# A change to a kernel

A Trainium2 kernel in raw Bass. Each change is traced through the code before it is run; then its result is given, and at the end why.

## The inputs

From the reference program:

~~~python
kernel_name = 'mk_hybrid_d2_jaxref_r8_54d479'
~~~

The reference program's inputs, by name, type and shape:

~~~text
L0_attn_a_x: float32 [4, 1024, 128]
L0_attn_a_qkv_w: float32 [128, 384]
L0_attn_a_qkv_b: float32 [384]
L0_attn_a_proj_w: float32 [128, 128]
L0_attn_a_proj_b: float32 [128]
L0_attn_b_W_A: float32 [128, 128]
L0_attn_b_W_B: float32 [128, 128]
L0_attn_b_W_C: float32 [128, 128]
L0_ffn_Wr: float32 [128, 32]
L0_ffn_br: float32 [32]
L0_ffn_Wg_s: float32 [128, 64]
L0_ffn_bg_s: float32 [64]
L0_ffn_Wu_s: float32 [128, 64]
L0_ffn_bu_s: float32 [64]
L0_ffn_Wd_s: float32 [64, 128]
L0_ffn_bd_s: float32 [128]
L0_ffn_Wg: float32 [32, 128, 64]
L0_ffn_bg: float32 [32, 64]
L0_ffn_Wu: float32 [32, 128, 64]
L0_ffn_bu: float32 [32, 64]
L0_ffn_Wd: float32 [32, 64, 128]
L0_ffn_bd: float32 [32, 128]
L1_attn_a_norm_scale: float32 [128]
L1_attn_a_in_w: float32 [128, 512]
L1_attn_a_in_b: float32 [512]
L1_attn_a_conv_w: float32 [4, 256]
L1_attn_a_conv_b: float32 [256]
L1_attn_a_xproj_w: float32 [256, 96]
L1_attn_a_dt_w: float32 [64, 256]
L1_attn_a_dt_b: float32 [256]
L1_attn_a_A_log: float32 [256, 16]
L1_attn_a_D: float32 [256]
L1_attn_a_out_w: float32 [256, 128]
L1_attn_a_out_b: float32 [128]
L1_attn_b_Wq: float32 [128, 64]
L1_attn_b_Wk: float32 [128, 64]
L1_attn_b_Wv: float32 [128, 128]
L1_attn_b_Wo: float32 [128, 128]
L1_attn_b_Wi: float32 [128, 8]
L1_attn_b_bi: float32 [8]
L1_attn_b_Wf: float32 [128, 8]
L1_attn_b_bf: float32 [8]
L1_attn_b_outnorm_w: float32 [8, 16]
L1_attn_b_Wdown: float32 [128, 128]
L1_ffn_gate_w: float32 [8, 128]
L1_ffn_w1: float32 [8, 128, 128]
L1_ffn_w2: float32 [8, 128, 128]
L1_ffn_w3: float32 [8, 128, 128]
L1_ffn_w1s: float32 [1, 128, 128]
L1_ffn_w2s: float32 [1, 128, 128]
L1_ffn_w3s: float32 [1, 128, 128]
~~~

## The kernel

This version passes the check below. Parts that the changes do not touch are left out, as marked.

~~~python
import concourse.bass as bass
from concourse import mybir
from contextlib import ExitStack
FP32 = mybir.dt.float32
FP32R = mybir.dt.float32r
BF16 = mybir.dt.bfloat16
ALU = mybir.AluOpType
ACT = mybir.ActivationFunctionType
AX = mybir.AxisListType
P = 128
NB, NT, C = 4, 1024, 128
SPB = NT // P
TILES = NB * SPB
SUP = 4
NSUP = TILES // SUP
W = SUP * P
# ... lines 17 to 22 left out
SSM_N, SSM_R, SSM_K = 16, 64, 4
# ... lines 24 to 31 left out
def build(nc, A, out, order=ORDER):
    ctx = ExitStack()
    with ctx:
        def sem(name):
            return ctx.enter_context(nc.semaphore(name))
        def sb(name, shape, dt=FP32, where=ctx):
            return where.enter_context(nc.sbuf_tensor(name, shape, dt))
        X = sb("X", [P, TILES, C])
        ident = sb("ident", [P, P])
        identb = sb("identb", [P, P], BF16)
        settle_cell = sb("settle_cell", [P, 1])
        ln_stats = sb("ln_stats", [P, SUP, 6])
        ln_mv = sb("ln_mv", [P, SUP, 2])
# ... lines 45 to 50 stand in the diff
        sel1 = sb("sel1", [3 * E1, E1, P], BF16)
        gate1_w = sb("gate1_w", [P, E1])
        sel0 = sb("sel0", [3 * E0, PAIRS, P], BF16)
# ... lines 54 to 61 left out
        lin_qkv_b = sb("lin_qkv_b", [P, 3 * C])
        lin_proj_w = sb("lin_proj_w", [P, C])
        lin_proj_b = sb("lin_proj_b", [P, C])
# ... lines 65 to 71 stand in the diff
        ssm_A_log = sb("ssm_A_log", [P, 2, SSM_N])
        ssm_norm = sb("ssm_norm", [P, 1])
        ssm_in_b = sb("ssm_in_b", [P, 4])
        ssm_conv_w = sb("ssm_conv_w", [P, 2, SSM_K])
        ssm_conv_b = sb("ssm_conv_b", [P, 2])
        ssm_dt_b = sb("ssm_dt_b", [P, 2])
        ssm_D = sb("ssm_D", [P, 2])
# ... lines 79 to 97 left out
        for blk in range(2):
# ... lines 99 to 133 left out
        rnn = {n: sb("rnn_" + n, shape, FP32, inner) for n, shape in (
            ("u", [P, 3]), ("v", [P, 3]), ("raw", [P, 3]), ("sq", [P, 3]), ("norm", [P, 3]), ("norm1", [P, 3]), ("inv", [P, 3]),
            ("isig", [P, 3]), ("ones", [P, P]), ("wT", [P, 3, P]), ("CT", [P, P]), ("xT", [P, 2, W]), ("U", [P, NB, SPB, P]),
            ("carry", [P, NB, P + 1]), ("L", [P, 10, P]), ("R", [P, 13, P]), ("G", [P, SPB, P]))}
        inner.close()
        region.close()
# ... lines 140 to 151 stand in the diff
            ("brows", [2, P], FP32), ("bcols", [P, 2], FP32), ("if_pad", [P, 2, 32], FP32), ("qk_pad", [P, 2, 2, P], FP32),
            ("ones", [P, P], BF16), ("indf", [P, MH], FP32), ("ind", [P, MH], BF16), ("head", [P, MH], FP32), ("heads", [P, 2, P], FP32), ("blocks", [P, 4], FP32),
            ("causal", [P, P], BF16), ("later", [P, 2], FP32), ("restart", [P, NT], FP32),
            ("xT", [P, NB * NT], FP32), ("gate", [P, NB * NT], FP32),
            ("i", [P, NT], FP32), ("f", [P, NT], FP32), ("e", [P, NT], FP32), ("u", [P, NT], FP32), ("l", [P, NT], FP32),
            ("m", [P, NT], FP32),
            ("part", [P, NT], BF16), ("a3", [P, NT], BF16), ("b3", [P, NT], BF16), ("mprev", [P, CHUNKS], FP32),
# ... lines 159 to 184 left out
        ln_rstd_done = sem("ln_rstd_done")
        xn_ready = sem("xn_ready")
        xn_turned = sem("xn_turned")
# ... lines 188 to 202 left out
        p_turned, p_wT, p_vec, p_raw, p_sq, p_sum, p_norm, p_sigma, p_scaled = (
            sem("p_" + n) for n in (
# ... lines 205 to 208 left out
                "norm",
                "sigma",
                "scaled"))
        r_bx, r_u, r_step, r_stepped, r_pow, r_power, r_jump, r_carried, r_out, r_add = (
            sem("r_" + n) for n in (
                "bx", "u",
                "step", "stepped",
# ... lines 216 to 226 stand in the diff
             "soft",
             "delta", "du",
             "bb", "bc",
             "bs",
             "da",
             "dbu",
# ... lines 233 to 239 stand in the diff
         g_c, g_oT, g_oTused, g_o, g_um, g_t, g_T, g_state, g_post, g_sq, g_pow, g_y, g_down, g_add) = (sem("g_" + n) for n in (
             "const",
             "ind",
             "pconst",
             "bias",
# ... lines 245 to 288 left out
        def setup_pool(e):
# ... lines 290 to 308 left out
            e.sem_inc(consts_ready, 1)
        def setup_scalar(e):
            e.wait_ge(st_loaded, 16 * 12)
            for k in range(3):
                nc.scalar.activation(f0_hi[:, k, :, :], st0[:, k, :, :], ACT.Copy).then_inc(hi_split, 1)
                kk = I0 if k == 2 else P
                nn = P if k == 2 else I0
                nc.scalar.activation(f0s_hi[0:kk, k, 0:nn], st0s[0:kk, k, 0:nn], ACT.Copy).then_inc(hi_split, 1)
            for k in range(3):
                nc.scalar.activation(f1_hi[:, k, :, :], st1[:, k, :, :], ACT.Copy).then_inc(hi_split, 1)
            e.wait_ge(loaded, 16 * n_loads[0])
            nc.scalar.activation(bd_parts[:, 0, :], bd_raw[:, :], ACT.Copy).then_inc(bd_step, 1)
        def setup_vector(e):
            for k in range(3):
                e.wait_ge(hi_split, 2 * k + 1)
                nc.vector.tensor_tensor(f0_lo[:, k, :, :], st0[:, k, :, :], f0_hi[:, k, :, :].bitcast(FP32),
                                        ALU.subtract).then_inc(lo_split, 1)
# ... lines 326 to 328 left out
                nc.vector.tensor_tensor(f0s_lo[0:kk, k, 0:nn], st0s[0:kk, k, 0:nn], f0s_hi[0:kk, k, 0:nn].bitcast(FP32),
                                        ALU.subtract).then_inc(lo_split, 1)
            for k in range(3):
                e.wait_ge(hi_split, 7 + k)
                nc.vector.tensor_tensor(f1_lo[:, k, :, :], st1[:, k, :, :], f1_hi[:, k, :, :].bitcast(FP32),
                                        ALU.subtract).then_inc(lo_split, 1)
            e.wait_ge(bd_step, 1)
            nc.vector.tensor_tensor(bd_rest[:, :], bd_raw[:, :], bd_parts[:, 0, :], ALU.subtract).then_inc(bd_step, 1)
# ... lines 337 to 339 left out
            nc.vector.tensor_tensor(bd_parts[:, 2, :], bd_rest[:, :], bd_parts[:, 1, :], ALU.subtract).then_inc(bd_step, 1)
# ... lines 341 to 356 left out
        def load_more(e):
            load(e, lin_qkv_w[:, :], A["L0_attn_a_qkv_w"])
            load(e, lin_qkv_b[:, :], row(A["L0_attn_a_qkv_b"]).to_broadcast([P, 3 * C]))
            load(e, lin_proj_w[:, :], A["L0_attn_a_proj_w"])
            load(e, lin_proj_b[:, :], row(A["L0_attn_a_proj_b"]).to_broadcast([P, C]))
            for k, n in enumerate("ABC"):
                load(e, rnn_w[:, k, :], A["L0_attn_b_W_" + n])
            a = "L1_attn_a_"
# ... lines 365 to 371 stand in the diff
            load(e, ssm_out_b[:, :], row(A[a + "out_b"]).to_broadcast([P, C]))
            a2 = "L1_attn_b_"
            for k, n in enumerate(("Wq", "Wk")):
# ... lines 375 to 378 left out
            for k, n in enumerate("if"):
                load(e, ml_if_w[:, k, :], A[a2 + "W" + n])
                load(e, ml_if_b[k:k + 1, :], row(A[a2 + "b" + n]))
            load(e, ml_norm_w[:, :], A[a2 + "outnorm_w"].rearrange("(a h) d -> a (h d)", a=1).to_broadcast([P, C]))
            load(e, ml_down_w[:, :], A[a2 + "Wdown"])
            load(e, ssm_A_log[:, :, :], A[a + "A_log"].rearrange("(k p) n -> p k n", p=P))
        def more_consts(step):
# ... lines 386 to 392 stand in the diff
            e.wait_ge(ln_stats_done, n + 1)
            settle(e)
            for k in range(SUP):
# ... lines 396 to 401 stand in the diff
            nc.gpsimd.tensor_tensor(ln_rstd[:, :], ln_var[:, :], minus_half[:, 0:SUP], ALU.pow).then_inc(ln_rstd_done, 1)
        def ln_vector_norm(e, n, i):
            e.wait_ge(ln_rstd_done, n + 1)
            e.wait_ge(xn_turned, n)
            for k in range(SUP):
                last = nc.vector.tensor_scalar(xn[:, k, :], X[:, bass.ds(i * SUP + k, 1), :], ln_mv[:, k, 0:1],
                                               ln_rstd[:, k:k + 1], ALU.subtract, ALU.mult)
            last.then_inc(xn_ready, 1)
        def ln_tensor(e, n, bank):
            e.wait_ge(xn_ready, n + 1)
            for k in range(SUP):
                last = nc.tensor.transpose(bank[:, k * P:(k + 1) * P], xn[:, k, :], ident[:, :])
            last.then_inc(xn_turned, 1)
# ... lines 415 to 454 left out
        GB, UB, WB, YB, MISC = banks[0:2], banks[2:4], banks[4:6], banks[6], banks[7]
# ... lines 456 to 519 left out
        def mlp_vector(e, m, ln0):
            D = mlp
            def prep(par, j, st):
# ... lines 523 to 527 left out
                elif st == 2:
# ... lines 529 to 533 left out
                    nc.vector.tensor_tensor(D["xl"][:, par, :], D["xT"][:, :], D["xh"][:, par, :].bitcast(FP32),
                                            ALU.subtract).then_inc(m_xs, 1)
                elif st in (4, 5):
# ... lines 537 to 541 left out
                    def split(w, rest, w3, E):
# ... lines 543 to 596 left out
                    nc.vector.tensor_tensor(D["gs"][:, b, :], GB[b][:, :], D["wb"][:, b, :], ALU.mult).then_inc(m_gs, 1)
            def front(par, j, q, mm, rr):
# ... lines 599 to 604 left out
                if m.kind == 0:
                    ins = nc.vector.scalar_tensor_tensor(dst, UB[b][0:K, :], bu_sb[0:K, q:q + 1], D["sil"][0:K, b, :],
                                                         ALU.add, ALU.mult)
                else:
                    ins = nc.vector.tensor_tensor(dst, UB[b][:, :], D["sil"][:, b, :], ALU.mult)
# ... lines 610 to 619 left out
            def finish(j, st):
                if st:
                    e.wait_ge(m_yt, j + (m.sup0 + 1))
                    at = bass.ds(j * SUP, SUP)
                    nc.vector.tensor_tensor(X[:, at, :], X[:, at, :], MISC[:, :].rearrange("p (k c) -> p k c", k=SUP),
                                            ALU.add).then_inc(m_xadd, 1)
# ... lines 626 to 631 left out
        def mlp_scalar(e, m, ln0):
            D = mlp
            def prep(par, j, st):
# ... lines 635 to 640 left out
                elif st == 3:
# ... lines 642 to 645 left out
                    if m.kind == 0:
                        nc.scalar.activation(D["aff"][0:E0, :], MISC[0:E0, :], ACT.Sigmoid,
                                             bias=router0_b[:, :]).then_inc(m_aff, 1)
# ... lines 649 to 670 left out
            def front(par, j, q, mm, rr):
                b, K, routed = (par * m.slots + q) % 2, m.width(q), q < m.routed
                if m.kind == 0:
                    e.wait_ge(m_gate, mm + 1)
                    ins = nc.scalar.activation(D["sil"][0:K, b, :], GB[b][0:K, :], ACT.Silu, bias=bg_sb[0:K, q:q + 1])
                elif routed:
                    e.wait_ge(m_gs, rr + (1 - m.spared))
                    ins = nc.scalar.activation(D["sil"][:, b, :], D["gs"][:, b, :], ACT.Silu)
                else:
                    e.wait_ge(m_gate, mm + 1)
                    ins = nc.scalar.activation(D["sil"][:, b, :], GB[b][:, :], ACT.Silu)
# ... lines 682 to 686 left out
            def finish(j, st):
                if st == 0:
                    e.wait_ge(m_down, (j + 1) * m.slots + (m.slot0 + CREDIT))
                    e.wait_ge(m_yt, j + m.sup0)
                    nc.scalar.activation(D["yT"][:, :], YB[:, :], ACT.Copy).then_inc(m_yT, 1)
# ... lines 692 to 704 left out
        def mlp_tensor(e, m, ln0):
            D = mlp
            E = E0 if m.kind == 0 else E1
# ... lines 708 to 771 left out
            def finish(j, st):
                if st:
                    e.wait_ge(m_yT, j + (m.sup0 + 1))
                    ready = 3 if m.kind == 1 and st == 1 else 2
                    e.wait_ge(m_wT, min(j + ready, NSUP) + m.sup0 if isinstance(j, int) else j + (m.sup0 + ready))
                    e.wait_ge(m_xadd, j + m.sup0)
                    for k in range(SUP):
                        last = nc.tensor.transpose(MISC[:, k * P:(k + 1) * P], D["yT"][:, k * P:(k + 1) * P], ident[:, :])
                    last.then_inc(m_yt, 1)
# ... lines 781 to 926 left out
                        lambda: nc.vector.tensor_scalar(D["norm1"][:, :], D["norm"][:, :], 1e-12, None, ALU.add),
# ... lines 928 to 947 left out
        def spectral_scalar(e, stage):
# ... lines 949 to 951 left out
            def half(n):
# ... lines 953 to 955 left out
                nc.scalar.activation(D["norm"][:, :], PW[1][:, 0:3], ACT.Sqrt).then_inc(p_norm, 1)
# ... lines 957 to 979 left out
        def rnn_vector(e, ln0):
# ... lines 981 to 990 left out
            for s in range(1, SPB):
                e.wait_ge(r_step, s)
                nc.vector.tensor_tensor(U[:, :, s, :], U[:, :, s, :], banks[3][:, :].rearrange("p (b j) -> p b j", b=NB),
                                        ALU.add).then_inc(r_stepped, 1)
            e.wait_ge(r_stepped, SPB - 1)
            nc.vector.tensor_copy(D["carry"][:, :, 1:P + 1], U[:, :, SPB - 1, :]).then_inc(r_carried, 1)
            for n in range(7):
# ... lines 998 to 1001 left out
                nc.vector.tensor_tensor(D["carry"][:, :, 1 + d:P + 1], D["carry"][:, :, 1 + d:P + 1],
                                        banks[3 + n % 2][:, 0:NB * (P - d)].rearrange("p (b j) -> p b j", b=NB),
                                        ALU.add).then_inc(r_carried, 1)
            for i in range(NSUP):
                e.wait_ge(r_out, i + 1)
                at = slice(i * SUP, (i + 1) * SUP)
                nc.vector.tensor_tensor(X[:, at, :], X[:, at, :], banks[5 + i % 2][:, :].rearrange("p (k c) -> p k c", k=SUP),
                                        ALU.add).then_inc(r_add, 1)
# ... lines 1010 to 1014 left out
        def rnn_scalar(e, ln0):
            D = rnn
            def stage(s, i, b, par):
                if s == 1:
                    e.wait_ge(xn_turned, i + (ln0 + 1))
                    e.wait_ge(r_bx, i - 1 if not isinstance(i, int) else max(i - 1, 0))
                    nc.scalar.activation(D["xT"][:, par, :], banks[0][:, :], ACT.Copy).then_inc(xT_ready, 1)
                elif s == 2:
                    e.wait_ge(r_bx, i + 1)
                    nc.scalar.activation(D["U"][:, :, :, :].rearrange("p b s j -> p (b s j)")[:, bass.ds(i * W, W)], banks[1 + par][:, :], ACT.Copy).then_inc(r_u, 1)
            spectral_scalar(e, stage)
            for n, (kind, k, _, _) in enumerate(RECIPES):
                e.wait_ge(r_pow, n + 1)
                dst = {"L": lambda: D["L"][:, LI[k], :], "R": lambda: D["R"][:, RI[k], :], "G": lambda: D["G"][:, k, :]}[kind]()
                nc.scalar.activation(dst, POWER_BANKS[n % 4][:, 0:P], ACT.Copy).then_inc(r_power, 1)
# ... lines 1030 to 1087 left out
                        nc.tensor.matmul(dst, U[:, b, s, :], D["CT"][:, :], start=True, stop=False)
                        last = nc.tensor.matmul(dst, carry[:, b, 0:P], D["G"][:, s + 1, :], start=False, stop=True)
                last.then_inc(r_out, 1)
# ... lines 1091 to 1103 stand in the diff
            def prepare(half, b, at, what):
                prep(what, b, half, at + PRODUCTS.get(what, 0))
            for piece in HALF0:
# ... lines 1107 to 1110 left out
            def body(b, is_first, last):
                for q in range(2 * SSM_N):
                    for ahead, piece in ((2, far), (1, front)) if lane == 2 else ((1, front), (2, far)):
                        if not (last and q + ahead >= 2 * SSM_N):
# ... lines 1115 to 1121 stand in the diff
                            prepare(1, b, b * 22 + 12, piece[0])
                    if not last:
                        for piece in HALF0:
                            if piece[lane] + SSM_N == q:
# ... lines 1126 to 1138 stand in the diff
        def ssm_vector(e, ln0):
            D = ssm
            def prep(what, b, half, at):
# ... lines 1142 to 1179 stand in the diff
                                                   ALU.subtract, ALU.subtract).then_inc(s_delta, 1)
# ... lines 1181 to 1222 stand in the diff
                    e.wait_ge(s_out, b * 2 + k + 1)
                    at = bass.ds(b * SPB + k * SUP, SUP)
# ... lines 1225 to 1233 stand in the diff
            ssm_order(e.Fori, 1, prep, nothing, nothing, back, finish, result)
        def evac_number(b, half, k):
            return 2 + k if started(b, half) else (b * 22 + (12 + k) if half else (b - 1) * 22 + (24 + k))
        def ssm_pool(e, ln0):
# ... lines 1238 to 1248 stand in the diff
                    nc.gpsimd.tensor_tensor(X[:, at, :], X[:, at, :], ssm_out_b[:, None, :].to_broadcast([P, SPB, C]),
                                            ALU.add).then_inc(s_pb, 1)
            def front(b, half, n):
                c = b * 2 + half
# ... lines 1253 to 1266 stand in the diff
            D = ssm
# ... lines 1268 to 1274 stand in the diff
                    nc.scalar.activation(D["xT"][:, :].rearrange("p (j s) -> p s j", s=SPB)[:, u * SUP:(u + 1) * SUP, :],
                                         PROD[u][:, :].rearrange("p (s j) -> p s j", s=SUP), ACT.Copy,
                                         scale=ssm_norm[:, :]).then_inc(s_evac, 1)
                elif what[0] == "h":
                    k = int(what[1])
                    if k == 0 and half == 1:
                        e.wait_ge(s_evac, at - 9)
                        nc.scalar.activation(D["hp"][:, 1, :, 0:SSM_K - 1], D["hp"][:, 0, :, W:W + SSM_K - 1], ACT.Copy)
                    ready(at)
                    nc.scalar.activation(D["hp"][:, half, k, SSM_K - 1:], PROD[k][:, :], ACT.Identity,
                                         bias=ssm_in_b[:, k:k + 1]).then_inc(s_evac, 1)
                elif what[0] == "g":
# ... lines 1287 to 1293 stand in the diff
                    ready(at)
                    nc.scalar.activation(D["cv"][:, half, k, :], PROD[k][:, :], ACT.Identity, bias=ssm_conv_b[:, k:k + 1]).then_inc(s_evac, 1)
                elif what == "silu":
                    e.wait_ge(s_evac, evac_number(b, half, 5) + 1)
                    nc.scalar.activation(D["cv"][:, half, :, :], D["cv"][:, half, :, :], ACT.Silu).then_inc(s_silu, 1)
                    nc.scalar.activation(D["gs"][:, half, :, :], D["gs"][:, half, :, :], ACT.Silu).then_inc(s_silu, 1)
                elif what == "ts":
                    ready(at)
# ... lines 1302 to 1309 stand in the diff
                    e.wait_ge(s_delta, c * 3)
                    nc.scalar.activation(D["zb"][:, k, :], PROD[k][:, :], ACT.Identity, bias=ssm_dt_b[:, k:k + 1]).then_inc(s_evac, 1)
                elif what == "soft":
                    e.wait_ge(s_evac, evac_number(b, half, 9) + 1)
                    for step, (dst, src, fn, scale, bias) in enumerate((
                            ("ez", "zb", ACT.Abs, 1.0, 0.0), ("ez", "ez", ACT.Exp, -1.0, 0.0),
                            ("uz", "ez", ACT.Identity, 1.0, 1.0), ("lz", "uz", ACT.Ln, 1.0, 0.0))):
                        for k in range(2):
                            if step:
                                e.wait_ge(s_soft, c * 8 + (2 * step - 1 + k))
                            nc.scalar.activation(D[dst][:, k, :], D[src][:, k, :], fn, scale=scale, bias=bias).then_inc(s_soft, 1)
# ... lines 1321 to 1327 stand in the diff
                if n == 0:
                    e.wait_ge(s_delta, c * 3 + 3)
                for blk in range(2):
                    u = c * UNITS + (2 * n + blk)
                    e.wait_ge(s_scan, u + (1 + RING - DA_RING))
                    nc.scalar.activation(DABANK[blk][:, :], D["delta"][:, half, blk, :], ACT.Exp,
                                         scale=D["negA"][:, blk, n:n + 1]).then_inc(s_da, 1)
            nc.scalar.preload_act_table(ACT.Ln)
            nc.scalar.activation(D["negA"][:, :, :], ssm_A_log[:, :, :], ACT.Exp).then_inc(s_const, 1)
            e.wait_ge(s_const, 7)
            ssm_order(e.Fori, 3, prep, far, front, nothing, nothing, nothing)
            e.sem_inc(xT_ready, NSUP)
        def ssm_tensor(e, ln0):
            D = ssm
            def free(b, half, k):
# ... lines 1343 to 1348 stand in the diff
                if k is None:
                    return
                if k < 0:
                    u = int(what[-1])
                    if not started(b, half):
                        e.wait_ge(s_evac, (b - 1) * 22 + (22 + u) - 1)
                    ln_tensor_to(e, b * 2 + u + ln0, PROD[u])
                    return
                free(b, half, k)
                xT = D["xT"][:, half * W:(half + 1) * W]
                if what[0] in "hg":
                    blk = int(what[1])
                    at_w = blk + (2 if what[0] == "g" else 0)
                    if what == "h0":
                        e.wait_ge(s_evac, evac_number(b, half, 0))
                    last = nc.tensor.matmul(PROD[blk][:, :], ssm_in_w[:, at_w * P:(at_w + 1) * P], xT, start=True, stop=True)
                elif what[0] == "c":
                    blk = int(what[1])
                    e.wait_ge(s_evac, evac_number(b, half, 1) + 1)
                    for tap in range(SSM_K):
                        last = nc.tensor.matmul(PROD[blk][:, :], D["diag"][:, blk, tap, :], D["hp"][:, half, blk, tap:tap + W],
                                                start=(tap == 0), stop=(tap == SSM_K - 1))
                elif what == "ts":
                    e.wait_ge(s_silu, c * 2 + 1)
                    for blk in range(2):
                        last = nc.tensor.matmul(PROD[0][0:SSM_R, :], ssm_xproj[:, blk, 0:SSM_R], D["cv"][:, half, blk, :],
# ... lines 1375 to 1381 stand in the diff
                    e.wait_ge(s_evac, evac_number(b, half, 6) + 1)
                    last = nc.tensor.matmul(PROD[blk][:, :], ssm_dt_w[:, blk * P:(blk + 1) * P], D["ts"][:, :], start=True, stop=True)
                last.then_inc(s_prod, 1)
            def ln_tensor_to(e, n, bank):
                e.wait_ge(xn_ready, n + 1)
                for k in range(SUP):
                    last = nc.tensor.transpose(bank[:, k * P:(k + 1) * P], xn[:, k, :], ident[:, :])
                last.then_inc(xn_turned, 1)
                e.sem_inc(s_prod, 1)
# ... lines 1391 to 1414 stand in the diff
                        s = k * SUP + t
                        for blk in range(2):
                            ins = nc.tensor.matmul(PROD[k][:, t * C:(t + 1) * C],
                                                   D["yb"][:, blk, :].rearrange("p (j s) -> p s j", s=SPB)[:, s, :],
                                                   ssm_out_w[:, blk, :], start=(blk == 0), stop=(blk == 1))
                    ins.then_inc(s_out, 1)
            e.wait_ge(s_const, 7)
# ... lines 1422 to 1453 left out
        def ml_vector(e, ln0):
# ... lines 1455 to 1468 left out
            nc.vector.tensor_copy(
                D["brows"][:, :].rearrange("p (b r h) -> p b r h", b=NB, h=MH)[:, :, 0:3, :],
                ml_if_b[:, None, None, :].to_broadcast([2, NB, 3, MH])).then_inc(g_const, 1)
# ... lines 1472 to 1476 left out
            nc.vector.reduce_sum(D["blocks"][:, :], ident[:, :].rearrange("p (h d) -> p h d", d=32), AX.X).then_inc(g_const, 1)
# ... lines 1478 to 1480 left out
            nc.vector.tensor_copy(D["heads"][:, :, :].rearrange("p g (h d) -> p (g h) d", d=32),
                                  D["head"][:, :, None].to_broadcast([P, MH, 32])).then_inc(g_ind, 1)
# ... lines 1483 to 1499 left out
            V.scalar_tensor_tensor(r["e"], r["u"], 1.0, r["e"], ALU.subtract, ALU.subtract).then_inc(g_rows, 1)
            e.wait_ge(g_rows, 11)
            V.scalar_tensor_tensor(r["l"], r["f"], 0.0, r["l"], ALU.min, ALU.subtract).then_inc(g_rows, 1)
            e.wait_ge(g_rows, 12)
            V.tensor_tensor(r["l"], r["l"], r["e"], ALU.add).then_inc(g_rows, 1)
            e.wait_ge(g_rows, 13)
            V.tensor_tensor_scan(r["L"], D["restart"][:, :], r["l"], 0.0, ALU.mult, ALU.add).then_inc(g_rows, 1)
            e.wait_ge(g_rows, 14)
            V.tensor_tensor_scan(r["m"], r["l"], r["i"], FAR, ALU.add, ALU.max).then_inc(g_rows, 1)
# ... lines 1509 to 1511 left out
            V.tensor_tensor(r["b"], r["L"], r["m"], ALU.subtract).then_inc(g_rows, 1)
            e.wait_ge(g_rows, 16)
            V.tensor_tensor(chunks(r["i"]), chunks(r["a"]), chunks(r["b"])[:, :, P - 1:P].to_broadcast([P, CHUNKS, P]), ALU.add)
            V.tensor_tensor(chunks(r["f"]), chunks(r["b"]), D["mprev"][:, :, None].to_broadcast([P, CHUNKS, P]),
                            ALU.add).then_inc(g_rows, 1)
            e.wait_ge(g_rows, 20)
            at = 20
            for x, parts in (("a", "a3"), ("b", "b3")):
                for k in range(2):
# ... lines 1521 to 1523 left out
                    V.scalar_tensor_tensor(r[parts] if k else r[x], r["part"], D["later"][:, k:k + 1], r[x], ALU.mult,
                                           ALU.add).then_inc(g_rows, 1)
# ... lines 1526 to 1537 left out
            def pre(c, par, k):
                if k == 0:
# ... lines 1540 to 1543 left out
                    V.tensor_copy(D["xc"][:, par, :].rearrange("p (b t) -> p b t", b=NB),
                                  D["xT"][:, :].rearrange("p (b t) -> p b t", b=NB)[:, :, bass.ds(c * P, P)]).then_inc(g_xc, 1)
# ... lines 1546 to 1578 left out
            def post(c, par, piece):
# ... lines 1580 to 1582 left out
                def steps(at, *todo):
# ... lines 1584 to 1667 left out
        def ml_scalar(e, ln0):
# ... lines 1669 to 1682 left out
            for k, name in ((1, "f"), (0, "i")):
                for half in range(2):
                    n += 1
                    e.wait_ge(g_gate, n)
                    nc.scalar.activation(D[name][:, half * W:(half + 1) * W], banks[n - 1][:, :], ACT.Tanh, scale=1.0 / GATE_CAP,
                                         bias=D["bcols"][:, k:k + 1]).then_inc(g_rows, 1)
# ... lines 1689 to 1870 left out
        def _(e):
# ... lines 1872 to 1874 left out
            for b in range(NB):
                e.dma_start(out[b].rearrange("(j s) c -> j s c", s=SPB), X[:, b * SPB:(b + 1) * SPB, :]).then_inc(stored, 16)
            e.wait_ge(stored, 16 * NB)
        @block.vector
        def _(e):
            for s in (m_upused, m_h, g_c, g_T):
                e.sem_inc(s, CREDIT)
            e.sem_inc(g_state, NB)
            e.sem_inc(s_scan, RING)
            run(e, "vector")
        @block.scalar
        def _(e):
            for s in (m_silu, m_wbs):
                e.sem_inc(s, CREDIT)
            e.sem_inc(s_da, RING)
            run(e, "scalar")
# ... lines 1891 to 1897 stand in the diff
            e.sem_inc(m_down, CREDIT)
            e.sem_inc(g_o, CREDIT)
            e.sem_inc(s_acc, RING)
# ... lines 1901 to 1917 left out
~~~

## The check

Each version is built for the chip and then run in the instruction-level simulator with its race detector on. The run must end, and the outputs must be finite and agree with the reference within bounds. A version can fail by a data race, a semaphore race, a deadlock, NaN or inf, wrong values, a read of memory that it has not written, or a refusal by the build. The simulator fills memory that was never written with NaN and refuses most reads of bytes that still belong to an earlier tile.

## Change 1, to the kernel above

~~~diff
--- before.py
+++ after.py
@@ -45,6 +45,8 @@
         ln_var = sb("ln_var", [P, SUP])
         ln_rstd = sb("ln_rstd", [P, SUP])
         minus_half = sb("minus_half", [P, P])
+        ln_nm = sb("ln_nm", [P, SUP])
+        ln_nb = sb("ln_nb", [P, SUP])
         xn = sb("xn", [P, SUP, C])
         f1_hi = sb("f1_hi", [P, 3, SLOTS1, P], FP32R)
         f1_lo = sb("f1_lo", [P, 3, SLOTS1, P], FP32R)
@@ -65,7 +67,7 @@
         rnn_w = sb("rnn_w", [P, 3, P])
         ssm_in_w = sb("ssm_in_w", [P, 4 * P])
         ssm_xproj = sb("ssm_xproj", [P, 2, SSM_R])
-        ssm_xbc = sb("ssm_xbc", [P, 2, 96])
+        ssm_xbc = sb("ssm_xbc", [P, 2, 64])
         ssm_dt_w = sb("ssm_dt_w", [SSM_R, 2 * P])
         ssm_out_w = sb("ssm_out_w", [P, 2, C])
         ssm_out_b = sb("ssm_out_b", [P, C])
@@ -140,12 +142,12 @@
         region = ExitStack()
         ssm = {n: sb("ssm_" + n, shape, dt, region) for n, shape, dt in (
             ("ms", [P, SUP], FP32), ("ms2", [P, SUP], FP32), ("xT", [P, NT], FP32), ("hp", [P, 2, 2, W + SSM_K - 1], FP32),
-            ("gs", [P, 2, 2, W], FP32), ("cv", [P, 2, 2, W], FP32), ("ts", [SSM_R, W], FP32), ("v0", [96, W], FP32),
-            ("r", [96, W], FP32), ("bc", [96, 2, W], BF16), ("zb", [P, 2, W], FP32), ("ez", [P, 2, W], FP32), ("uz", [P, 2, W], FP32), ("lz", [P, 2, W], FP32),
+            ("gs", [P, 2, 2, W], FP32), ("cv", [P, 2, 2, W], FP32), ("ts", [SSM_R, W], FP32),
+            ("bc", [64, 2, W], FP32R), ("zb", [P, 2, W], FP32), ("ez", [P, 2, W], FP32), ("uz", [P, 2, W], FP32), ("lz", [P, 2, W], FP32),
             ("delta", [P, 2, 2, W], FP32), ("du", [P, 2, 2, W], FP32), ("negA", [P, 2, SSM_N], FP32),
-            ("last", [P, 2 * SSM_N], FP32), ("bs", [P, 2, W], FP32), ("dbu", [P, 4, W], FP32),
-            ("st", [P, 4, W], FP32), ("sc", [P, 4, W], FP32), ("y2", [P, 2, W], FP32), ("yb", [P, 2, NT], FP32),
-            ("sel1", [96, 32], FP32), ("sel", [96, 32, P], BF16), ("diag", [P, 2, SSM_K, P], FP32))}
+            ("last", [P, SSM_N, 2], FP32), ("eps", [P, SUP], FP32), ("bs", [P, 2, W], FP32), ("dbu", [P, 2, 2, W], FP32),
+            ("st", [P, 2, 2, W], FP32), ("sc", [P, 2, 2, W], FP32), ("yb", [P, 2, NT], FP32),
+            ("sel1", [64, 32], FP32), ("sel", [64, 32, P], FP32R), ("diag", [P, 2, SSM_K, P], FP32), ("diagD", [P, 2, P], FP32))}
         region.close()
         region = ExitStack()
         ml = {n: sb("ml_" + n, shape, dt, region) for n, shape, dt in (
@@ -216,11 +218,11 @@
                 "pow", "power",
                 "jump", "carried",
                 "out", "add"))
-        (s_const, s_diag, s_rms, s_rpow, s_prod, s_evac, s_silu, s_split, s_soft, s_delta, s_du, s_bb, s_bc, s_bs, s_da, s_dbu, s_scan,
-         s_mult, s_acc, s_y, s_y3, s_out, s_oadd, s_pb) = (sem("s_" + n) for n in (
+        (s_const, s_diag, s_rms, s_rpow, s_nb, s_prod, s_evac, s_silu, s_split, s_soft, s_delta, s_du, s_bb, s_bc, s_bs, s_da, s_dbu, s_scan,
+         s_mult, s_acc, s_y, s_out, s_oadd, s_pb) = (sem("s_" + n) for n in (
              "const",
              "diag",
-             "rms", "rpow",
+             "rms", "rpow", "nb",
              "prod", "evac",
              "silu",
              "split",
@@ -233,7 +235,7 @@
              "scan",
              "mult",
              "acc",
-             "y", "y3",
+             "y",
              "out", "oadd",
              "pb"))
         (g_const, g_ind, g_pconst, g_bias, g_open, g_opened, g_gate, g_rows, g_turn, g_xc, g_bm, g_b0, g_b0used, g_vk, g_vkused, g_kw, g_e, g_D, g_s,
@@ -365,7 +367,7 @@
             load(e, ssm_in_w[:, :], A[a + "in_w"])
             xw = A[a + "xproj_w"].rearrange("(k p) n -> p k n", p=P)
             load(e, ssm_xproj[:, :, :], xw[:, :, 0:SSM_R])
-            for j in range(3):
+            for j in range(2):
                 load(e, ssm_xbc[:, :, 32 * j:32 * (j + 1)], xw[:, :, SSM_R:SSM_R + 32])
             load(e, ssm_dt_w[:, :], A[a + "dt_w"])
             load(e, ssm_out_w[:, :, :], A[a + "out_w"].rearrange("(k p) n -> p k n", p=P))
@@ -386,7 +388,7 @@
             pass
         def settle(e):
             nc.vector.memset(settle_cell[:, :], 0.0)
-        def ln_vector_stats(e, n, i):
+        def ln_vector_stats(e, n, i, negate=False):
             for k in range(SUP):
                 last = nc.vector.bn_stats(ln_stats[:, k, :], X[:, bass.ds(i * SUP + k, 1), :])
             last.then_inc(ln_stats_done, 1)
@@ -396,6 +398,8 @@
                 last = nc.vector.bn_aggr(ln_mv[:, k, :], ln_stats[:, k, :])
             last.then_inc(ln_mv_done, 1)
             e.wait_ge(ln_mv_done, n + 1)
+            if negate:
+                nc.vector.tensor_scalar(ln_nm[:, :], ln_mv[:, :, 0], -1.0, None, ALU.mult)
             nc.vector.tensor_scalar(ln_var[:, :], ln_mv[:, :, 1], LN_EPS, None, ALU.add).then_inc(ln_var_done, 1)
         def ln_pool(e, n):
             e.wait_ge(ln_var_done, n + 1)
@@ -1091,13 +1095,13 @@
         YBANK, BBANK, CBANK, DABANK, PROD = banks[0:2], banks[2], banks[3], banks[4:6], banks[6:8]
         UNITS, RING, DA_RING = 2 * SSM_N, 4, 2
         HALF1 = [("bias", 0, 0, 0), ("h0", 0, 0, 1), ("h1", 0, 0, 1), ("g0", 0, 3, 4), ("g1", 0, 3, 4), ("c0", 0, 5, 6), ("c1", 0, 6, 7),
-                 ("silu", 0, 0, 8), ("ts", 0, 9, 10), ("bc", 0, 10, 11), ("split", 12, 0, 0), ("dt0", 0, 11, 12),
-                 ("dt1", 0, 12, 13), ("soft", 0, 0, 13), ("delta", 14, 0, 0)]
-        HALF0 = [("stats0", -6, 0, 0), ("rms0", -5, 0, 0), ("norm0", -4, -3, -2), ("stats1", -3, 0, 0), ("rms1", -2, 0, 0),
-                 ("norm1", -1, 0, 1), ("h0", 0, 2, 3), ("h1", 0, 2, 3), ("g0", 0, 4, 5), ("g1", 0, 4, 5), ("c0", 0, 6, 7),
-                 ("c1", 0, 7, 8), ("silu", 0, 0, 9), ("ts", 0, 10, 11), ("bc", 0, 11, 12), ("split", 13, 0, 0),
-                 ("dt0", 0, 12, 13), ("dt1", 0, 13, 13), ("soft", 0, 0, 13), ("delta", 14, 0, 0)]
-        RESULT_AT = 2
+                 ("silu", 0, 0, 8), ("ts", 0, 9, 10), ("bc", 0, 10, 11), ("split", 11, 0, 0), ("dt0", 0, 11, 12),
+                 ("dt1", 0, 12, 12), ("soft", 0, 0, 12), ("delta", 13, 0, 0)]
+        HALF0 = [("stats0", -8, 0, 0), ("xn0", 0, 0, -6), ("norm0", 0, -4, -3), ("stats1", -5, 0, 0), ("xn1", 0, 0, -3),
+                 ("norm1", 0, -2, -1), ("h0", 0, 0, 1), ("h1", 0, 0, 1), ("g0", 0, 3, 4), ("g1", 0, 3, 4), ("c0", 0, 5, 6),
+                 ("c1", 0, 6, 7), ("silu", 0, 0, 8), ("ts", 0, 9, 10), ("bc", 0, 10, 11), ("split", 11, 0, 0),
+                 ("dt0", 0, 11, 12), ("dt1", 0, 12, 12), ("soft", 0, 0, 12), ("delta", 13, 0, 0)]
+        RESULT_AT = {1: 3, 2: 2, 3: 2}
         PRODUCTS = {"norm0": -2, "norm1": -1, "h0": 0, "h1": 1, "g0": 2, "g1": 3, "c0": 4, "c1": 5, "ts": 6, "bc": 7,
                     "dt0": 8, "dt1": 9}
         def ssm_order(fori, lane, prep, far, front, back, finish, result):
@@ -1115,7 +1119,7 @@
                             piece(b + (q + ahead) // (2 * SSM_N), (q + ahead) // SSM_N % 2, (q + ahead) % SSM_N)
                     if lane != 2:
                         back(b, q // SSM_N, q % SSM_N)
-                    if q == RESULT_AT and not is_first:
+                    if q == RESULT_AT[lane] and not is_first:
                         result(b - 1, False)
                     for piece in HALF1:
                         if piece[lane] == q:
@@ -1126,13 +1130,11 @@
                                 prepare(0, b + 1, b * 22 + 24, piece[0])
                     if lane == 2:
                         back(b, q // SSM_N, q % SSM_N)
-                    if q == SSM_N - 1:
-                        finish(b, 0)
-                finish(b, 1)
             body(0, True, False)
             with fori(0, NB - 2) as it:
                 body(it + 1, False, False)
             body(NB - 1, False, True)
+            finish(NB - 1, 1)
             result(NB - 1, True)
         def started(b, half):
             return isinstance(b, int) and b == 0 and half == 0
@@ -1142,38 +1144,16 @@
                 c = b * 2 + half
                 if what[:-1] == "stats":
                     i = b * 2 + int(what[-1])
-                    ln_vector_stats(e, i + ln0, i)
-                elif what[:-1] == "rms":
-                    i = b * 2 + int(what[-1])
-                    e.wait_ge(ln_rstd_done, i + (ln0 + 1))
-                    nc.vector.tensor_tensor(D["ms"][:, :], ln_rstd[:, :], ln_rstd[:, :], ALU.mult).then_inc(s_rms, 1)
-                    e.wait_ge(s_rms, i * 4 + 1)
-                    nc.vector.tensor_tensor(D["ms"][:, :], D["ms"][:, :], ln_mv[:, :, 1], ALU.mult).then_inc(s_rms, 1)
-                    e.wait_ge(s_rms, i * 4 + 2)
-                    nc.vector.tensor_scalar(D["ms"][:, :], D["ms"][:, :], 1e-6, None, ALU.add).then_inc(s_rms, 1)
-                elif what[:-1] == "norm":
-                    i = b * 2 + int(what[-1])
-                    e.wait_ge(s_rpow, i + 1)
-                    nc.vector.tensor_tensor(ln_rstd[:, :], ln_rstd[:, :], D["ms2"][:, :], ALU.mult).then_inc(s_rms, 1)
-                    e.wait_ge(s_rms, i * 4 + 4)
-                    ln_vector_norm(e, i + ln0, i)
+                    e.wait_ge(s_nb, i)
+                    ln_vector_stats(e, i + ln0, i, negate=True)
                 elif what == "split":
-                    if not started(b, half):
-                        e.wait_ge(s_bc, (c - 1) * SSM_N)
                     e.wait_ge(s_evac, evac_number(b, half, 7) + 1)
-                    bc, v0, r = D["bc"][:, half, :], D["v0"], D["r"]
-                    steps = (lambda: nc.vector.tensor_copy(bc[0:96], v0[0:96, :]),
-                             lambda: nc.vector.tensor_tensor(r[:, :], v0[:, :], bc[0:96], ALU.subtract),
-                             lambda: [nc.vector.tensor_copy(bc[32 * j:32 * (j + 1)], r[32 * j:32 * (j + 1), :]) for j in (1, 2)][-1],
-                             lambda: nc.vector.tensor_tensor(bc[64:96], r[64:96, :], bc[64:96], ALU.subtract))
-                    for k, ins in enumerate(steps):
-                        if k:
-                            e.wait_ge(s_split, c * 4 + k)
-                        ins().then_inc(s_split, 1)
+                    lo = D["bc"][32:64, half, :]
+                    nc.vector.tensor_tensor(lo, PROD[1][32:64, :], lo.bitcast(FP32), ALU.subtract).then_inc(s_split, 1)
                 elif what == "delta":
                     if not started(b, half):
                         e.wait_ge(s_da, (c - 1) * UNITS + RING)
-                        e.wait_ge(s_dbu, (c - 1) * UNITS + RING)
+                        e.wait_ge(s_dbu, (c - 1) * SSM_N + 2)
                     delta = D["delta"][:, half, :, :]
                     e.wait_ge(s_soft, c * 8 + 6)
                     nc.vector.scalar_tensor_tensor(D["ez"][:, :, :], D["uz"][:, :, :], 1.0, D["ez"][:, :, :],
@@ -1181,42 +1161,34 @@
                     e.wait_ge(s_soft, c * 8 + 8)
                     nc.vector.scalar_tensor_tensor(delta, D["zb"][:, :, :], 0.0, D["lz"][:, :, :], ALU.max,
                                                    ALU.add).then_inc(s_delta, 1)
-                    e.wait_ge(s_delta, c * 3 + 2)
-                    nc.vector.tensor_tensor(delta, delta, D["ez"][:, :, :], ALU.subtract).then_inc(s_delta, 1)
-                    e.wait_ge(s_delta, c * 3 + 3)
-                    nc.vector.tensor_tensor(D["du"][:, half, :, :], D["delta"][:, half, :, :], D["cv"][:, half, :, :],
-                                            ALU.mult).then_inc(s_du, 1)
             def back(b, half, n):
-                c = b * 2 + half
+                c, k = b * 2 + half, n % 2
+                e.wait_ge(s_dbu, c * SSM_N + (n + 3))
                 for blk in range(2):
                     u = c * UNITS + (2 * n + blk)
-                    ring = (2 * n + blk) % RING
                     e.wait_ge(s_da, u + (RING + 1))
-                    e.wait_ge(s_dbu, u + (RING + 1))
-                    last = D["last"][:, 2 * n + blk:2 * n + blk + 1]
-                    nc.vector.tensor_tensor_scan(D["st"][:, ring, :], DABANK[blk][:, :], D["dbu"][:, ring, :],
-                                                 last if half else 0.0, ALU.mult, ALU.add).then_inc(s_scan, 1)
-                for blk in range(2):
-                    u = c * UNITS + (2 * n + blk)
-                    ring = (2 * n + blk) % RING
-                    e.wait_ge(s_scan, u + (RING + 1))
-                    if half == 0:
-                        nc.vector.tensor_copy(D["last"][:, 2 * n + blk:2 * n + blk + 1], D["st"][:, ring, W - 1:W])
-                    if blk == 0:
-                        e.wait_ge(s_bc, c * SSM_N + (n + 1))
-                    e.wait_ge(s_acc, u + 1)
-                    nc.vector.tensor_tensor(D["sc"][:, ring, :], D["st"][:, ring, :], CBANK[:, :], ALU.mult).then_inc(s_mult, 1)
+                    nc.vector.tensor_tensor_scan(D["st"][:, k, blk, :], DABANK[blk][:, :], D["dbu"][:, k, blk, :],
+                                                 D["last"][:, n, blk:blk + 1] if half else 0.0, ALU.mult,
+                                                 ALU.add).then_inc(s_scan, 1)
+                if n == 0 and half:
+                    finish(b, 0)
+                elif n == 0 and not started(b, half):
+                    finish(b - 1, 1)
+                e.wait_ge(s_scan, c * UNITS + (2 * n + 2 + RING))
+                if half == 0:
+                    nc.vector.tensor_copy(D["last"][:, n, :], D["st"][:, k, :, W - 1])
+                e.wait_ge(s_bc, c * SSM_N + (n + 1))
+                e.wait_ge(s_acc, c * UNITS + (2 * n + 2))
+                nc.vector.tensor_tensor(D["sc"][:, k, :, :], D["st"][:, k, :, :], CBANK[:, None, :].to_broadcast([P, 2, W]),
+                                        ALU.mult).then_inc(s_mult, 1)
             def finish(b, half):
                 c = b * 2 + half
                 e.wait_ge(s_acc, (c + 1) * UNITS + RING)
                 if not first(b):
                     e.wait_ge(s_out, b * 2)
                 for blk in range(2):
-                    nc.vector.scalar_tensor_tensor(D["y2"][:, blk, :], D["cv"][:, half, blk, :], ssm_D[:, blk:blk + 1],
-                                                   YBANK[blk][:, :], ALU.mult, ALU.add).then_inc(s_y, 1)
-                e.wait_ge(s_y, c * 2 + 2)
-                nc.vector.tensor_tensor(D["yb"][:, :, half * W:(half + 1) * W], D["y2"][:, :, :], D["gs"][:, half, :, :],
-                                        ALU.mult).then_inc(s_y3, 1)
+                    nc.vector.tensor_tensor(D["yb"][:, blk, half * W:(half + 1) * W], YBANK[blk][:, :], D["gs"][:, half, blk, :],
+                                            ALU.mult).then_inc(s_y, 1)
             def result(b, last):
                 e.wait_ge(s_pb, b + 1)
                 for k in range(2):
@@ -1225,9 +1197,9 @@
                     nc.vector.tensor_tensor(X[:, at, :], X[:, at, :], PROD[k][:, :].rearrange("p (k c) -> p k c", k=SUP),
                                             ALU.add).then_inc(s_oadd, 1)
             nc.vector.memset(D["hp"][:, 0, :, 0:SSM_K - 1], 0.0)
-            nc.vector.reduce_sum(D["sel1"][:, :], ident[0:96, 0:96].rearrange("p (j m) -> p m j", j=3), AX.X).then_inc(s_diag, 1)
+            nc.vector.reduce_sum(D["sel1"][:, :], ident[0:64, 0:64].rearrange("p (j m) -> p m j", j=2), AX.X).then_inc(s_diag, 1)
             e.wait_ge(s_diag, 1)
-            nc.vector.tensor_copy(D["sel"][:, :, :], D["sel1"][:, :, None].to_broadcast([96, 32, P])).then_inc(s_const, 1)
+            nc.vector.tensor_copy(D["sel"][:, :, :], D["sel1"][:, :, None].to_broadcast([64, 32, P])).then_inc(s_const, 1)
             e.wait_ge(s_const, 6)
             nc.vector.tensor_scalar(D["negA"][:, :, :], D["negA"][:, :, :], -1.0, None, ALU.mult).then_inc(s_const, 1)
             e.wait_ge(s_const, 7)
@@ -1238,11 +1210,29 @@
             D = ssm
             def prep(what, b, half, at):
                 i = b * 2 + int(what[-1]) if what[-1] in "01" else None
+                c = b * 2 + half
                 if what[:-1] == "stats":
+                    e.wait_ge(xn_ready, i + ln0)
                     ln_pool(e, i + ln0)
-                elif what[:-1] == "rms":
+                    ms, ms2 = D["ms"][:, :], D["ms2"][:, :]
+                    e.wait_ge(ln_rstd_done, i + (ln0 + 1))
+                    nc.gpsimd.tensor_tensor(ms, ln_rstd[:, :], ln_rstd[:, :], ALU.mult).then_inc(s_rms, 1)
+                    e.wait_ge(s_rms, i * 4 + 1)
+                    nc.gpsimd.tensor_tensor(ms, ms, ln_mv[:, :, 1], ALU.mult).then_inc(s_rms, 1)
+                    e.wait_ge(s_rms, i * 4 + 2)
+                    nc.gpsimd.tensor_tensor(ms, ms, D["eps"][:, :], ALU.add).then_inc(s_rms, 1)
                     e.wait_ge(s_rms, i * 4 + 3)
-                    nc.gpsimd.tensor_tensor(D["ms2"][:, :], D["ms"][:, :], minus_half[:, 0:SUP], ALU.pow).then_inc(s_rpow, 1)
+                    nc.gpsimd.tensor_tensor(ms2, ms, minus_half[:, 0:SUP], ALU.pow).then_inc(s_rpow, 1)
+                    e.wait_ge(s_rpow, i + 1)
+                    nc.gpsimd.tensor_tensor(ln_rstd[:, :], ln_rstd[:, :], ms2, ALU.mult).then_inc(s_rms, 1)
+                    e.wait_ge(s_rms, i * 4 + 4)
+                    nc.gpsimd.tensor_tensor(ln_nb[:, :], ln_nm[:, :], ln_rstd[:, :], ALU.mult).then_inc(s_nb, 1)
+                elif what == "delta":
+                    delta = D["delta"][:, half, :, :]
+                    e.wait_ge(s_delta, c * 3 + 2)
+                    nc.gpsimd.tensor_tensor(delta, delta, D["ez"][:, :, :], ALU.subtract).then_inc(s_delta, 1)
+                    e.wait_ge(s_delta, c * 3 + 3)
+                    nc.gpsimd.tensor_tensor(D["du"][:, half, :, :], delta, D["cv"][:, half, :, :], ALU.mult).then_inc(s_du, 1)
                 elif what == "bias":
                     e.wait_ge(xn_ready, b * 2 + (ln0 + 2))
                     at = bass.ds(b * SPB, SPB)
@@ -1253,14 +1243,14 @@
                 if n == 0:
                     e.wait_ge(s_du, c + 1)
                 e.wait_ge(s_bs, c * SSM_N + (n + 1))
-                for blk in range(2):
-                    u = c * UNITS + (2 * n + blk)
-                    e.wait_ge(s_scan, u + 1)
-                    nc.gpsimd.tensor_tensor(D["dbu"][:, (2 * n + blk) % RING, :], D["du"][:, half, blk, :], D["bs"][:, n % 2, :],
-                                            ALU.mult).then_inc(s_dbu, 1)
+                e.wait_ge(s_scan, c * UNITS + (2 * n + 2))
+                nc.gpsimd.tensor_tensor(D["dbu"][:, n % 2, :, :], D["du"][:, half, :, :],
+                                        D["bs"][:, n % 2, None, :].to_broadcast([P, 2, W]), ALU.mult).then_inc(s_dbu, 1)
+            nc.gpsimd.memset(D["eps"][:, :], 1e-6)
             for blk in range(2):
                 for k in range(SSM_K):
-                    last = nc.gpsimd.tensor_scalar(D["diag"][:, blk, k, :], ident[:, :], ssm_conv_w[:, blk, k:k + 1], None, ALU.mult)
+                    nc.gpsimd.tensor_scalar(D["diag"][:, blk, k, :], ident[:, :], ssm_conv_w[:, blk, k:k + 1], None, ALU.mult)
+                last = nc.gpsimd.tensor_scalar(D["diagD"][:, blk, :], ident[:, :], ssm_D[:, blk:blk + 1], None, ALU.mult)
             last.then_inc(s_const, 4)
             ssm_order(e.Fori, 1, prep, nothing, front, nothing, nothing, nothing)
         def ssm_scalar(e, ln0):
@@ -1268,7 +1258,15 @@
             ready = lambda at: e.wait_ge(s_prod, at + 1)
             def prep(what, b, half, at):
                 c = b * 2 + half
-                if what[:-1] == "norm":
+                if what[:-1] == "xn":
+                    i = b * 2 + int(what[-1])
+                    e.wait_ge(s_nb, i + 1)
+                    e.wait_ge(xn_turned, i + ln0)
+                    for k in range(SUP):
+                        last = nc.scalar.activation(xn[:, k, :], X[:, bass.ds(i * SUP + k, 1), :], ACT.Identity,
+                                                    bias=ln_nb[:, k:k + 1], scale=ln_rstd[:, k:k + 1])
+                    last.then_inc(xn_ready, 1)
+                elif what[:-1] == "norm":
                     u = int(what[-1])
                     i = b * 2 + u
                     e.wait_ge(xn_turned, i + (ln0 + 1))
@@ -1287,7 +1285,7 @@
                     k = int(what[1])
                     ready(at)
                     if not started(b, half):
-                        e.wait_ge(s_y3, c - 1)
+                        e.wait_ge(s_y, (c - 1) * 2)
                     nc.scalar.activation(D["gs"][:, half, k, :], PROD[k][:, :], ACT.Identity, bias=ssm_in_b[:, 2 + k:3 + k]).then_inc(s_evac, 1)
                 elif what[0] == "c":
                     k = int(what[1])
@@ -1302,8 +1300,9 @@
                     nc.scalar.activation(D["ts"][:, :], PROD[0][0:SSM_R, :], ACT.Copy).then_inc(s_evac, 1)
                 elif what == "bc":
                     ready(at)
-                    e.wait_ge(s_split, c * 4)
-                    nc.scalar.activation(D["v0"][:, :], PROD[1][0:96, :], ACT.Copy).then_inc(s_evac, 1)
+                    if not started(b, half):
+                        e.wait_ge(s_bc, (c - 1) * SSM_N)
+                    nc.scalar.activation(D["bc"][:, half, :], PROD[1][0:64, :], ACT.Copy).then_inc(s_evac, 1)
                 elif what[:2] == "dt":
                     k = int(what[2])
                     ready(at)
@@ -1321,7 +1320,7 @@
             def far(b, half, n):
                 c = b * 2 + half
                 e.wait_ge(s_bb, c * SSM_N + (n + 1))
-                e.wait_ge(s_dbu, c * UNITS + (2 * n + RING - 2))
+                e.wait_ge(s_dbu, c * SSM_N + (n + 1))
                 nc.scalar.activation(D["bs"][:, n % 2, :], BBANK[:, :], ACT.Copy).then_inc(s_bs, 1)
             def front(b, half, n):
                 c = b * 2 + half
@@ -1343,6 +1342,8 @@
                 e.wait_ge(s_evac, evac_number(b, half, k) - 1)
                 if half == 1 and k in (2, 3) and not first(b):
                     e.wait_ge(s_oadd, b * 2)
+                if k == 9:
+                    e.wait_ge(s_split, b * 2 + half + 1)
             def prep(what, b, half, at):
                 c = b * 2 + half
                 k = PRODUCTS.get(what)
@@ -1375,7 +1376,7 @@
                                                 start=(blk == 0), stop=(blk == 1))
                 elif what == "bc":
                     for blk in range(2):
-                        last = nc.tensor.matmul(PROD[1][0:96, :], ssm_xbc[:, blk, :], D["cv"][:, half, blk, :],
+                        last = nc.tensor.matmul(PROD[1][0:64, :], ssm_xbc[:, blk, :], D["cv"][:, half, blk, :],
                                                 start=(blk == 0), stop=(blk == 1))
                 else:
                     blk = int(what[2])
@@ -1391,24 +1392,26 @@
             def far(b, half, n):
                 c = b * 2 + half
                 if n == 0:
-                    e.wait_ge(s_split, c * 4 + 4)
+                    e.wait_ge(s_split, c + 1)
                 e.wait_ge(s_bs, c * SSM_N + n)
                 nc.tensor.matmul(BBANK[:, :], D["sel"][:, n, :], D["bc"][:, half, :], start=True, stop=True).then_inc(s_bb, 1)
             def front(b, half, n):
                 c = b * 2 + half
-                e.wait_ge(s_mult, c * UNITS + 2 * n)
+                e.wait_ge(s_mult, c * SSM_N + n)
                 nc.tensor.matmul(CBANK[:, :], D["sel"][:, SSM_N + n, :], D["bc"][:, half, :], start=True, stop=True).then_inc(s_bc, 1)
             def back(b, half, n):
                 c = b * 2 + half
                 if n == 0:
                     e.wait_ge(s_y, c * 2)
+                if n == 0:
+                    for blk in range(2):
+                        nc.tensor.matmul(YBANK[blk][:, :], D["diagD"][:, blk, :], D["cv"][:, half, blk, :], start=True, stop=False)
+                e.wait_ge(s_mult, c * SSM_N + (n + 1))
                 for blk in range(2):
-                    u = c * UNITS + (2 * n + blk)
-                    e.wait_ge(s_mult, u + 1)
-                    nc.tensor.matmul(YBANK[blk][:, :], ident[:, :], D["sc"][:, (2 * n + blk) % RING, :], start=(n == 0),
+                    nc.tensor.matmul(YBANK[blk][:, :], ident[:, :], D["sc"][:, n % 2, blk, :], start=False,
                                      stop=(n == SSM_N - 1)).then_inc(s_acc, 1)
             def result(b, last):
-                e.wait_ge(s_y3, b * 2 + 2)
+                e.wait_ge(s_y, b * 4 + 4)
                 e.wait_ge(s_evac, b * 22 + (22 if last else 36))
                 for k in range(2):
                     for t in range(SUP):
@@ -1891,7 +1894,7 @@
         @block.gpsimd
         def _(e):
             e.sem_inc(m_hl, CREDIT)
-            e.sem_inc(s_dbu, RING)
+            e.sem_inc(s_dbu, 2)
             run(e, "gpsimd")
         @block.tensor
         def _(e):
~~~

### Trace

1. Hunks in order.
- New `ln_nm`, `ln_nb` [P, SUP]. `ssm_xbc` goes from 96 to 64 columns.
- SSM region: `v0`, `r`, `y2` go. `bc` becomes [64,2,W] FP32R, `sel` becomes FP32R, `last`/`dbu`/`st`/`sc` are reshaped, `eps` and `diagD` are added.
- Semaphores: `s_nb` in, `s_y3` out. The `ssm_xbc` load loop makes two trips.
- `ln_vector_stats` gains `negate`. The HALF tables and `RESULT_AT` change. `finish` leaves the body of the shared order.
- Vector: rms and norm removed, one-step `split`, shorter `delta`, paired `back`, `finish` moved into `back`.
- Pool: rms chain, end of delta, paired `dbu`, `eps`, `diagD`.
- Scalar: `xn` pieces, `gs` wait on `s_y`, `bc` evacuation, `far` wait.
- Tensor: `free` for k==9, 64-row `bc`, `far`/`front`/`back`/`result` waits, D term by matmul. `s_dbu` starts at 2.

2. Normalisation writes. Vector stats for i waits `s_nb, i`, so pool has finished reading `ln_mv`, `ln_nm` and `ln_var` of i-1. `ln_nm` has no increment of its own, but `ln_var_done` sits on the next Vector instruction, and that queue is strict FIFO by the Trainium skill's ScalarE/VectorE queue text. Pool waits `xn_ready, i + ln0` before `ln_pool` rewrites `ln_rstd`, so Scalar has finished reading `ln_rstd` and `ln_nb` of i-1.

3. Pool chain for i=0: `s_rms` goes 1, 2, 3, then `s_rpow` 1, `s_rms` 4, `s_nb` 1. Each read follows a wait on its producer (i*4+1, +2, +3, i+1, i*4+4). For i=1 it runs 5..8. Is `eps` written in time? Its memset precedes the chain on pool. The wait `s_rms, i * 4 + 2` before the read is for an increment on later pool work, which covers the memset.

4. Who increments `xn_ready` now? Scalar does in this phase, Vector in the others. Scalar's first increment follows `s_nb` 1, which follows pool's `xn_ready >= ln0`, so Vector's earlier ones are all in. The next Vector norm waits `xn_turned, n`, behind Tensor's `xn_ready`. No wait can be met by the wrong one. Scalar writes `xn` after `xn_turned, i + ln0`. Pool's bias add to X waits `xn_ready, b*2+ln0+2`, after Scalar's reads of X.

5. `split`. Rows 0-31 and 32-63 of PROD[1] carry the same columns. Scalar rounds all 64 rows to FP32R. Vector turns rows 32-63 into x minus its rounded value, with one PSUM and one SBUF operand, both starting at partition 32. `sel` sums rows m and m+32 (j=2, m=32), giving hi+lo. Both matmul operands are FP32R outputs. Could dt1 overwrite PROD[1] under the Vector read? The `if k == 9:` wait needs `s_split` c+1, and one increment per chunk gives exactly that. dt0 uses PROD[0], so the banks differ.

6. `bc` reuse: Scalar waits `s_bc, (c-1)*SSM_N`, so all C matmuls of c-2 are done, with the B matmuls earlier in the Tensor queue. c=1 waits 0 on an untouched half.

7. Does `s_delta` mix engines harmfully? Vector makes c*3+1 and +2, pool +3. Vector's first for c+1 needs `s_soft` of c+1, which follows `e.wait_ge(s_delta, c * 3)` in Scalar's dt piece, covering pool's third. Pool's read of `cv` follows the silu through `s_soft`. The old `delta` and `du` halves are guarded by `s_da` and by `s_dbu, (c-1)*SSM_N+2`, real count (c-1)*16.

8. Rings, c=0. Vector n=0: `s_dbu` 3 is real 1. Pool n=2: `s_scan` 6 is real 2, so n=0 is scanned and slot 0 is free. n=1 waits 4, already the initial RING. Scalar far n=2: `s_dbu` 3, dbu 0 done, bs[0] free. Vector mult n=2: `s_acc` 6, real 2, so sc[0] is consumed. n=15: `s_acc` 32, real 28, so 0..13 are done. Tensor front n waits `s_mult` n, so CBANK is read. `s_scan` after the pair: 2n+6, real 2n+2, covers the `st` reads.

9. YBANK: Tensor n=0 waits `s_y, c*2`, two per finish. The diagD matmul has start=True, and later ones add onto its written bits. `diagD` is covered by `s_const` 7. `cv` after silu is covered by the earlier `s_silu, c*2+1` wait in "ts". Is `cv` overwritten by c+2 too soon? Scalar's write waits `s_prod` of a conv matmul issued after back(c,0), and pool's `du` read is covered by the gs wait `s_y, (c-1)*2`. Pool reads `ssm_D`; its load wait is in left-out lines.

10. Deferred `finish`. At chunk c, n=0, Vector scans, then finishes c-1 with `s_acc` c*32+4, that is all of Tensor's c-1 work, issued before its q=0 of this chunk. Tensor back(c,0) waits on that finish, and finish needs nothing from it, so there is no cycle. Result(b-1) waits `s_y` 4b in Tensor at q=2, with finish(b-1,1) on Vector at q=0. `yb` is protected by `s_out, b*2`. The last chunk has `finish(NB - 1, 1)` before result. `gs` is overwritten after `s_y, (c-1)*2`, meaning chunks up to c-2.

11. Schedule, q=2..3: Tensor front(3), result, then g0 waits `s_oadd, b*2`. Vector at q=3 does back(3), needing from Tensor only bc(3) and acc of n=1, then result. No cycle. Result's PROD use waits for h0 and h1 (22(b-1)+36 = 22b+14).

12. Schedule, q=8..15. Stats0 at 8, Scalar xn0 at 10, stats1 at 11. Vector split at 11 needs Scalar bc at 11, which needs Tensor bc at 10. Tensor at 12: dt0 was at 11, dt1, then norm0 waiting evac 22b+21, that is dt0 evacuated by Scalar at 12. Scalar reaches it after front(13) (scan 12) and far(14) (`s_bb` from Tensor's start of 12). Scalar norm0 precedes xn1 at 13, and xn1 needs `xn_turned` of norm0. Norm1 is at 14/15. Soft at 12, delta at 13 on Vector then pool, front(next 0) at 15. Tensor far(next 0) at 14 has its split. Product order stays 12..21, 22, 23, 24. The prologue follows list order, and Vector's stats1 needs only pool's first chain.

13. Lane-0 filler: "xn0" in Tensor gives `PRODUCTS.get` None and returns; Vector and pool ignore it. "stats" in Scalar matches nothing.

14. Space: `sel` +8 KiB, `bc` +2, `diagD` +1, against `v0`, `r`, `y2` -8, so about +3 KiB in one region that shares space with others. The total cannot be formed from the printed lines.

15. Operands: the mult reads `sc`'s source in SBUF and CBANK in PSUM, one PSUM input. Pool touches SBUF only. The initial-state pointer `last[:, n, blk:blk+1]` is [P,1], written a chunk earlier.

16. Nothing found. The riskiest access is Vector's direct read of PROD[1] in `split`, closed by the `k == 9` wait. Remaining risks are the unseen space total and the schedule's hidden prologue lines. The forecast is a pass.

Verdict before the run: it passes the check (chance of passing: 85 in 100).

### Result

The version failed with a semaphore race.

~~~text
SemaphoreRace: Activation (I-8516) waits for semaphore $158 s_prod >= 22, which can be met by PE (I-16133) (incremented it to 22) and also by PE (I-16140) (incremented it to 23): on hardware the wait may pass after either.
~~~

## Trying a fix

The Activation wait `s_prod >= 22` is `ready(21)` of dt1 in half 1 of b=0, at 12 + 9. PE I-16133 is that dt1 matmul, making 22. Seven instructions on come two waits, four transposes and `e.sem_inc(s_prod, 1)` of `ln_tensor_to`, I-16140, making 23. That sequencer increment does not wait for matmuls to complete. Norm0's wait, `s_evac` 21, covers only dt0, so the increment follows neither dt1's increment nor Scalar's wait. The change gave norm0 Tensor entry -4: q=12, directly behind dt1; what set it off is dt1's Scalar entry, moved from 13 to 12, ahead of Scalar's far(15), whose wait `s_bb` 16 had proved dt1's matmul complete. The repair must order 23 after 22. Attaching it to a transpose does so for both norms and keeps the schedule; no other printed `s_prod` increment is detached.

~~~diff
--- before.py
+++ after.py
@@ -1388,6 +1388,7 @@
                 for k in range(SUP):
                     last = nc.tensor.transpose(bank[:, k * P:(k + 1) * P], xn[:, k, :], ident[:, :])
+                    if k == 0:
+                        last.then_inc(s_prod, 1)
                 last.then_inc(xn_turned, 1)
-                e.sem_inc(s_prod, 1)
             def far(b, half, n):
                 c = b * 2 + half
~~~

The increment to 23 now comes at the completion of a TensorE instruction behind dt1's matmul, and these complete in program order, as h0 and h1 already rely on. Each norm still adds one, so every product number stands. Scalar's norm pieces wait on `xn_turned`, still carried by the last transpose, so the earlier `s_prod` increment releases no read. A second fault behind this first message is the main risk. Chance of passing: 80 in 100.

The patched version passed the check.

The pass confirms that the detached increment was the fault, and the patch cures it: the count now rises when a TensorE instruction completes, although the patched version was not run on a chip. It adds no wait and takes back no part of the change. The increment now follows the completion of the first transpose, where the bare one followed only the dispatch of all four; Scalar's norm pieces wait on `xn_turned`. The prologue's norms use the same helper, so their increments are attached too. The try asked for more than is needed when it said that the repair must order 23 after 22: an order of 23 after Scalar's wait for 22 would also have been enough.

## Why change 1 failed

The deciding rule is on the Trainium skill's PSUM page: a sequencer-only increment waits for earlier instructions to be dispatched, not completed. On a chip (not run), Scalar could therefore read PROD[1] before or while dt1 writes it. The first kernel had the same weak wait. There `back`, `far` and `front` stood between, but a printed wait protected it: Scalar's dt1 stood at 13, behind far(15), whose wait `s_bb` 16 is met by Tensor's far(15) matmul, issued behind dt1's.

The trace in hindsight. Step 12 went wrong. It wrote that norm0 waits for "evac 22b+21, that is dt0 evacuated by Scalar at 12", and used the number only to look for a deadlock. It then closed with "Product order stays 12..21, 22, 23, 24", taking Tensor's issue order for the order of the increments.

The changed table would have shown the danger: in `("dt1", 0, 12, 12)` Scalar's dt1 moved from 13 to 12, ahead of its far(15), and norm0 now shares dt1's Tensor slot, where HALF1 is walked first. The next question is what kind of increment each piece ends in. Dt1 ends in a `then_inc` on a matmul; in the failing version `ln_tensor_to` ended in a bare `sem_inc`.

Step 4 asked which increments can meet a wait, but only for `xn_ready`. Step 16 then named the `split` read as the riskiest access and missed this one.

To carry over. When a change moves a step that ends in a bare `sem_inc` behind an engine instruction that increments the same semaphore, or moves the consumer of that instruction's count earlier, check that a wait before the `sem_inc` proves that the instruction has completed or that the consumer of its count has passed, or that an earlier wait of the consumer proves that the instruction has completed. If none does, put the increment on an engine instruction of the step that completes after the first one, or add such a wait.
